# A change to a kernel

A Trainium2 kernel in raw Bass. Each change is traced through the code before it is run; then its result is given, and at the end why.

## The inputs

From the reference program:

~~~python
kernel_name = 'mk_xattn_ffn_d2_seqx_r8_28faa9'
~~~

The reference program's inputs, by name, type and shape:

~~~text
x: float32 [4, 512, 128]
ctx_1024: float32 [4, 77, 128]
mask_BxSxS2_ik0: int32 [4, 512, 77]
L0_xattn_fm_w: float32 [8, 8]
L0_xattn_fm_b: float32 [8]
L0_xattn_fc_w: float32 [128, 256]
L0_xattn_fc_b: float32 [128]
L0_ffn_gate_W: float32 [128, 8]
L0_ffn_W1: float32 [8, 128, 64]
L0_ffn_b1: float32 [8, 64]
L0_ffn_W2: float32 [8, 64, 128]
L0_ffn_b2: float32 [8, 128]
L0_ffn_Ws1: float32 [128, 64]
L0_ffn_bs1: float32 [64]
L0_ffn_Ws2: float32 [64, 128]
L0_ffn_bs2: float32 [128]
L0_ffn_route_scale: float32 []
L1_xattn_Wq: float32 [128, 128]
L1_xattn_bq: float32 [128]
L1_xattn_Wk: float32 [128, 128]
L1_xattn_bk: float32 [128]
L1_xattn_Wv: float32 [128, 128]
L1_xattn_bv: float32 [128]
L1_xattn_Wo: float32 [128, 128]
L1_xattn_bo: float32 [128]
L1_ffn_gate_w: float32 [8, 128]
L1_ffn_gate_up_w: float32 [8, 1024, 128]
L1_ffn_down_w: float32 [8, 128, 512]
~~~

## The kernel

This version passes the check below. Parts that the changes do not touch are left out, as marked.

~~~python
from contextlib import ExitStack
import concourse.bass as bass
from concourse import mybir
F32 = mybir.dt.float32
F32R = mybir.dt.float32r
BF16 = mybir.dt.bfloat16
I32 = mybir.dt.int32
ALU = mybir.AluOpType
ACT = mybir.ActivationFunctionType
AX = mybir.AxisListType
P = 128
NB, SEQ, D = 4, 512, 128
NI = SEQ // P
KEYS = 77
HEADS, HD, FD = 16, 8, 16
GH = 4
NG = HEADS // GH
GK = GH * KEYS
R = P // GH
E0, H0 = 8, 64
E1, F1 = 8, 512
NT = NB * NI
CH = 2
ROWS = NT * P
NBLK = CH * NT + E1 - 1
EPS = 1e-5
BIG = 3.0e38
SCALE = float(D) ** -0.5
UNUSED = -1.0e4
RING = 4
STEPS = NB * NG
def maxima(G, part):
    if part == 2:
        return [(NB - 1, n) for n in range(NI)] if G == 2 * NG - 1 else []
    if G < 2 * NG:
        b, n = G // NG + 1, NI * (G % NG) + 2 * part
    elif G < 3 * NG - 1:
        b, n = NB - 1, NI * (G % NG + 1) + 2 * part
    else:
        return []
    return [(b, n), (b, n + 1)]
TURN_MAX = {NG - 1: 1, 2 * NG - 1: 2, 3 * NG - 2: 3}
TURN_KEYS = {2: 1, NG: 2, 2 * NG + 1: 3}
TURN_XN = {1: 2, NG + 1: 3}
EARLY = 2
ACT_APPLY = ((3, 0), (3, 1))
GR = 32
FC_ROW = 3 * E0 + 1
BR = 3 * GR
HOT_POOL = range(18, 23)
HOT_ACT = range(23, 32)
AHEAD = 2
ACT_Y = 1
RING_D = 4
HOT_ORDER = [0, 1, 23, 2, 3, 24, 4, 5, 18, 6, 7, 25, 8, 9, 26, 10, 11, 19, 12, 27, 13, 14, 28, 20, 15, 16, 29, 17, 21, 30, 31, 22]
XR = 4
UNROLL = 8
PACK = 6
LOOP0 = 4
LOOP1 = LOOP0 + (NBLK - 1 - LOOP0) // UNROLL * UNROLL
LAST_Y = NBLK - 3
def two_layer_kernel(nc, A, out):
    with ExitStack() as ctx:
        def sem(name):
            return ctx.enter_context(nc.semaphore(name))
        def sb(name, shape, dt=F32, at=ctx):
            return at.enter_context(nc.sbuf_tensor(name, shape, dt))
        ps = ctx.enter_context(nc.psum_tensor("ps", [P, 8, 512], F32))
        bank = [ps[:, i, :] for i in range(8)]
        x = sb("x", [P, NB, NI, D])
        xn = sb("xn", [P, NB, NI, D])
        xnT = sb("xnT", [P, NB, SEQ])
        stats = sb("stats", [P, NB, NI, 6])
        mv = sb("mv", [P, NB, NI, 2])
        rstd = sb("rstd", [P, NB, NI])
        ident = sb("ident", [P, P])
        identb = sb("identb", [P, P], BF16)
        neghalf = sb("neghalf", [P, NI])
        bo = sb("bo", [P, D])
        pack1 = sb("pack1", [P, E0 * H0 + H0 + E0 + 4 * D + 4])
        W1 = pack1[:, 0:E0 * H0]
# ... lines 82 to 123 left out
        oT = sb("oT", [P, 2, SEQ], at=l0)
        ctxT = sb("ctxT", [P, NB * KEYS], at=l0)
        pack0 = sb("pack0", [P, P + 2 + GH], at=l0)
        Wz = pack0[:, 0:P]
        fmb = pack0[:, P:P + 1]
        sgn = pack0[:, P + 1:P + 2]
        maskJ = pack0[:, P + 2:P + 2 + GH]
        bz = sb("bz", [P, 1], at=l0)
        warm = sb("warm", [P, 1], at=l0)
        KT = sb("KT", [P, NB * KEYS], at=l0)
        VT = sb("VT", [P, NB * KEYS], at=l0)
        mx = sb("mx", [P, 2, NI, HEADS], at=l0)
        mT = sb("mT", [HEADS, 2, SEQ], at=l0)
        rec = sb("rec", [P, 2, NI, GH], at=l0)
        on = sb("on", [P, 2, NI, HEADS * FD], at=l0)
        onT = sb("onT", [P, NI, 2, P], at=l0)
        l0.close()
        mlp = ExitStack()
        hraw = sb("hraw", [P, 2, SEQ], at=mlp)
        hg = sb("hg", [P, 2, 4, SEQ], at=mlp)
        hs = sb("hs", [P, 2, SEQ // 2], at=mlp)
        gT3 = sb("gT3", [BR, NB, SEQ], BF16, at=mlp)
        mlp.close()
        r_hot = sb("r_hot", [P, CH * NT, P], BF16)
        dist = sb("dist", [P, RING_D, P], BF16)
        b_hot = sb("b_hot", [P, CH * NT, NBLK], BF16)
        gl = sb("gl", [P, 2, F1])
        hh = sb("hh", [P, 2, F1])
        hhT = sb("hhT", [P, 2, 4, P])
        xg = sb("xg", [P, XR, D])
        xghi = sb("xghi", [P, 2, P], F32R)
        xglo = sb("xglo", [P, 2, P], F32R)
        yb = sb("yb", [P, 2, D])
        yl = sb("yl", [P, 3, D])
        m_kq = sb("m_kq", [1, NBLK * E1])
        scm = sb("scm", [P, 2, NI])
        shift = sb("shift", [P, 2, NI])
        nmean = sb("nmean", [P, NI])
        nmr = sb("nmr", [P, 2, NB, NI])
        pr = sb("pr", [P, NB, NI, KEYS])
        prT = sb("prT", [KEYS, 2, SEQ])
        srec = sb("srec", [P, 2, NI])
        uphi = sb("uphi", [P, E1 * 2 * F1], F32R)
        dnT = sb("dnT", [P, E1 * F1])
        onehot = sb("onehot", [P, CH, NT, E1])
        wgt = sb("wgt", [P, CH, NT])
        cnt = sb("cnt", [P, NT + 1, E1], BF16)
        lower = sb("lower", [P, P], BF16)
        onesb = sb("onesb", [P, P], BF16)
        before = sb("before", [P, E1, E1])
        iota_k = sb("iota_k", [P, NBLK])
        iota_kb = sb("iota_kb", [P, NBLK], BF16)
        iota_r = sb("iota_r", [P, P], BF16)
        token = sb("token", [P, CH * NT])
        minus = sb("minus", [P, CH * NT])
        pad_row = sb("pad_row", [P, NBLK])
        m_ni = sb("m_ni", [P, 2, E1], I32)
        m_bb = sb("m_bb", [P, E1])
        m_ce = sb("m_ce", [P, E1])
        m_lt = sb("m_lt", [P, E1, E1])
        m_at = sb("m_at", [P, NT, E1])
        m_pos = sb("m_pos", [P, CH * NT])
        m_posi = sb("m_posi", [P, 3, CH * NT], I32)
        m_posf = sb("m_posf", [P, CH * NT])
        m_blk = sb("m_blk", [P, CH * NT], BF16)
        m_pe = sb("m_pe", [P, CH, NT, E1])
        m_k = m_kq[0:1, :].rearrange("p (k e) -> p k e", e=E1)
        m_kf = sb("m_kf", [1, NBLK])
        blk_e = sb("blk_e", [1, NBLK], I32)
        m_pack = sb("m_pack", [1, NBLK])
        blk_es = sb("blk_es", [1, NBLK + PACK], I32)
        used = sb("used", [1, 1], I32)
        row_i = sb("row_i", [P, 4, NBLK], I32)
        row_f = sb("row_f", [P, NBLK])
        src_row = sb("src_row", [P, NBLK], I32)
        dst_row = sb("dst_row", [P, NBLK], I32)
        yc = [xn[:, :, :, :], xnT[:, :, :].rearrange("p b (i d) -> p b i d", i=NI)]
        xn_dram = nc.dram_tensor("xn_dram", (ROWS, D), F32, kind="Internal").ap()
        y_dram = nc.dram_tensor("y_dram", (CH * ROWS + NBLK * P, D), F32, kind="Internal").ap()
        XT3 = (5, 0, 5, 0)
        def load_sem(name):
            return sem("ld_" + name)
        ld_x = [load_sem(f"x{b}") for b in range(NB)]
        ld_l0, ld_ctx, ld_w, ld_small, ld_mask = (load_sem(n) for n in ("l0", "ctx", "w", "small", "mask"))
        ld_up = [load_sem(f"up{e}") for e in range(E1)]
        ld_dn = [load_sem(f"dn{e}") for e in range(E1)]
        stored = sem("stored")
        pool_ident, pool_const, pool_moe, pool_mask, pool_pad, pool_kb = (
            sem("pool_" + n) for n in ("ident", "const", "moe", "mask", "pad", "kb"))
        pool_rstd, pool_bias = sem("pool_rstd"), sem("pool_bias")
        dve_route = sem("dve_route")
        dve_zero, pool_zero, pool_qh = sem("dve_zero"), sem("pool_zero"), sem("pool_qh")
        dve_link = sem("dve_link")
        dve_bz, pe_kz, act_kst, pe_vt, act_vx = (sem(n) for n in ("dve_bz", "pe_kz", "act_kst", "pe_vt", "act_vx"))
        pe_fold, dve_fold = sem("pe_fold"), sem("dve_fold")
        dve_mv, dve_xn, pe_xT, xT_ready = sem("dve_mv"), sem("dve_xn"), sem("pe_xT"), sem("act_xT")
        pe_z, act_qs = sem("pe_z"), sem("act_qs")
        pe_max, dve_max, pe_nmT, act_mT = (sem(n) for n in ("pe_max", "dve_max", "pe_nmT", "act_mT"))
        shifted = [[sem(f"shifted{h}{g}") for g in range(NG)] for h in range(2)]
        pe_sc, act_ex, pe_av, act_oT, pe_T, dve_on, pe_onT, act_onT, pe_fc = (
            sem(n) for n in ("pe_sc", "act_ex", "pe_av", "act_oT", "pe_T", "dve_on", "pe_onT", "act_onT", "pe_fc"))
        dve_x = sem("dve_x")
        pe_lg, act_lg, dve_g, pe_gT, dve_gT, pe_G, pe_h, act_h, dve_hg, pe_y = (
            sem(n) for n in ("pe_lg", "act_lg", "dve_g", "pe_gT", "dve_gT", "pe_G", "pe_h", "act_h", "dve_hg", "pe_y"))
        pe_s1, dve_s1, act_s1, pe_pT, act_pT, pe_o1 = (sem(n) for n in ("pe_s1", "dve_s1", "act_s1", "pe_pT", "act_pT", "pe_o1"))
        xn2_ready = [[sem(f"xn{k}{b}") for b in range(NB)] for k in (2, 3)]
        act_hi, dve_lo = sem("act_hi"), sem("dve_lo")
        dve_cnt, pe_rank, dve_hot, pe_inv, dve_idx = (sem(n) for n in ("dve_cnt", "pe_rank", "dve_hot", "pe_inv", "dve_idx"))
        pe_xg, dve_xg, pe_up, act_gl, dve_h, pe_hT, act_hT, pe_y1, dve_y1 = (
            sem(n) for n in ("pe_xg", "dve_xg", "pe_up", "act_gl", "dve_h", "pe_hT", "act_hT", "pe_y1", "dve_y1"))
        dve_posf, dve_bhot, dve_rhot, pool_rhot, act_rhot, act_dist, dve_src = (
            sem(n) for n in ("dve_posf", "dve_bhot", "dve_rhot", "pool_rhot", "act_rhot", "act_dist", "dve_src"))
        xn_stored = sem("xn_stored")
        gathered = [sem(f"gathered{r}") for r in range(XR)]
        scattered = [sem("scattered0"), sem("scattered1")]
        y_loaded = [[sem(f"y_loaded{c}{b}") for b in range(NB)] for c in range(CH)]
        act_y, act_y1, dve_y, dve_out = sem("act_y"), sem("act_y1"), sem("dve_y"), sem("dve_out")
        x_dram = A["x"].rearrange("b (p i) d -> b p i d", p=P)
        out_dram = out.rearrange("b (p i) d -> b p i d", p=P)
        mask_dram = A["mask_BxSxS2_ik0"].rearrange("b (p i) k -> b p i k", p=P)
        xn_rows = xn_dram.rearrange("(p n) d -> p n d", p=P)
        y_rows = y_dram[0:CH * ROWS, :].rearrange("(p c n) d -> p c n d", p=P, c=CH)
        def row(name):
            return A[name].rearrange("(a n) -> a n", a=1)
        def col(name):
            return A[name].rearrange("(n a) -> n a", a=1)
        def everywhere(name, n=P):
            return A[name].partition_broadcast(n)
        block = ctx.enter_context(nc.Block())
        N_SMALL = 8
        @block.sync
        def _(sp):
            sp.dma_start(x[:, 0, 0:2, :], x_dram[0][:, 0:2, :]).then_inc(ld_x[0], 16)
            sp.dma_start(x[:, 0, 2:4, :], x_dram[0][:, 2:4, :]).then_inc(ld_x[0], 16)
            sp.dma_start(pack0[:, :], A["pack0"]).then_inc(ld_l0, 16)
            sp.dma_start(ctxT[:, :], A["ctx_1024"]).then_inc(ld_ctx, 16)
            for b in range(1, NB):
# ... lines 261 to 271 left out
            def up_weights(e):
                sp.dma_start(uplo[:, 2 * F1 * e:2 * F1 * (e + 1)].bitcast(F32), A["up"][e]).then_inc(ld_up[e], 16)
# ... lines 274 to 290 left out
            sp.wait_ge(dve_hot, 1)
            filled = sp.value_load(used[0:1, 0:1], min_val=CH * NT, max_val=NBLK)
            sp.wait_ge(scattered[0], (filled + 1) // 2 * 16)
            sp.wait_ge(scattered[1], filled // 2 * 16)
            for b in range(NB):
                for c in range(CH):
                    sp.dma_start(yc[c][:, b, :, :], y_rows[:, c, b * NI:(b + 1) * NI, :]).then_inc(y_loaded[c][b], 16)
            for b in range(NB):
# ... lines 299 to 302 left out
            sp.wait_ge(stored, 16 * NB)
        def wide(ap, *shape):
            return ap.to_broadcast(list(shape))
        @block.gpsimd
        def _(g):
            link = [0]
            def ordered(ins):
                link[0] += 1
                ins.then_inc(pool_const, 1)
                g.wait_ge(pool_const, link[0])
            def band(t, pattern, mult, width, base=0):
                ordered(g.affine_select(out=t, in_=t, compare_op=ALU.is_ge, fill=0.0, base=base,
                                        pattern=pattern, channel_multiplier=mult))
                ordered(g.affine_select(out=t, in_=t, compare_op=ALU.is_ge, fill=0.0, base=width - 1 - base,
                                        pattern=[[-s, n] for s, n in pattern], channel_multiplier=-mult))
            def layernorm_rstd(k, b):
                g.wait_ge(dve_mv, k * NB + b + 1)
                ordered(g.tensor_scalar(rstd[:, b, :], mv[:, b, :, 1], EPS, None, ALU.add))
                power = g.tensor_tensor(rstd[:, b, :], rstd[:, b, :], neghalf[:, :], ALU.pow)
                if (k, b) in ACT_APPLY:
                    ordered(power)
                    ordered(g.tensor_scalar(nmean[:, :], mv[:, b, :, 0], -1.0, None, ALU.mult))
                    g.tensor_tensor(nmr[:, k - 2, b, :], nmean[:, :], rstd[:, b, :], ALU.mult).then_inc(pool_rstd, 1)
                else:
                    power.then_inc(pool_rstd, 1)
# ... lines 328 to 333 left out
            def spread_keys(b, g0, g1):
                n = g1 - g0
                g.tensor_tensor(kb[:, b, g0:g1, :].bitcast(F32R).rearrange("p g (j k) -> p g j k", j=GH),
                                wide(kst[:, g0:g1, b * KEYS:(b + 1) * KEYS].unsqueeze(2), P, n, GH, KEYS),
                                wide(maskJ[:, :].unsqueeze(1).unsqueeze(3), P, n, GH, KEYS), ALU.mult).then_inc(pool_kb, 1)
            def round_queries(b, q):
                if b >= 2:
                    g.wait_ge(pe_max, HEADS * (b - 1))
                g.wait_ge(act_qs, NG * b + q + 1)
                g.tensor_copy(qh[:, b % 2, q, :], qs[:, b, q, :]).then_inc(pool_qh, 1)
# ... lines 344 to 358 left out
            spread_keys(3, 0, NG)
            ordered(g.iota(iota8[:, :, :], pattern=[[0, NT], [-1, E0]], base=E0, channel_multiplier=0,
                           allow_small_or_imprecise_dtypes=True))
            for part in range(3):
                ordered(g.memset(selGt[:, part, :], 1.0))
                band(selGt[:, part, :], [[1, 4 * P]], -H0, H0, base=H0 * E0 * part)
            ordered(g.tensor_tensor(selGt[:, 0, :], selGt[:, 0, :], selGt[:, 1, :], ALU.add))
            ordered(g.tensor_tensor(selGt[:, 0, :], selGt[:, 0, :], selGt[:, 2, :], ALU.add))
# ... lines 367 to 386 left out
            g.memset(Vo[:, :, D:D + 1], 1.0).then_inc(pool_moe, 1)
            layernorm_rstd(1, 0)
            layernorm_rstd(1, 1)
            g.wait_ge(dve_fold, 4)
            g.tensor_tensor(maskb[:, :, :].rearrange("p b (i k) -> p b i k", i=NI),
                            maskb[:, :, :].rearrange("p b (i k) -> p b i k", i=NI),
                            wide(keyc[:, :].rearrange("p (b i k) -> p b i k", b=NB, i=1), P, NB, NI, KEYS), ALU.add)\
                .then_inc(pool_mask, 1)
            for b in range(2, NB):
                layernorm_rstd(1, b)
            def const(t, value=None, **iota):
                if value is not None:
                    ordered(g.memset(t, value))
                else:
                    ordered(g.iota(t, allow_small_or_imprecise_dtypes=True, **iota))
            const(lower[:, :], 1.0)
            ordered(g.affine_select(out=lower[:, :], in_=lower[:, :], compare_op=ALU.is_gt, fill=0.0, base=0,
                                    pattern=[[1, P]], channel_multiplier=-1))
            const(onesb[:, :], 1.0)
            const(cnt[:, NT, :], 0.0)
            const(before[:, :, :], 1.0)
            ordered(g.affine_select(out=before[:, :, :], in_=before[:, :, :], compare_op=ALU.is_gt, fill=0.0, base=0,
                                    pattern=[[1, E1], [-1, E1]], channel_multiplier=0))
            const(iota_k[:, :], pattern=[[1, NBLK]], base=0, channel_multiplier=0)
            const(iota_r[:, :], pattern=[[1, P]], base=0, channel_multiplier=0)
            const(iota_kb[:, :], pattern=[[1, NBLK]], base=0, channel_multiplier=0)
            const(token[:, 0:1], pattern=[[0, 1]], base=P, channel_multiplier=1)
            ordered(g.tensor_scalar(token[:, 0:1], token[:, 0:1], 1.0 / 64, None, ALU.mult))
            for w in (1, 2, 4, 8, 16):
                ordered(g.tensor_scalar(token[:, w:2 * w], token[:, 0:w], float(2 ** w), None, ALU.mult))
            ordered(g.tensor_scalar(minus[:, :], token[:, :], -1.0, None, ALU.mult))
            g.iota(pad_row[:, :], pattern=[[P, NBLK]], base=CH * ROWS, channel_multiplier=1,
                   allow_small_or_imprecise_dtypes=True).then_inc(pool_pad, 1)
            for b in range(NB):
                layernorm_rstd(2, b)
            for b in range(NB):
                layernorm_rstd(3, b)
            def gather(k):
                if k >= XR:
                    g.wait_ge(pe_xg, k - XR + 1)
                g.indirect_dma_start(xg[:, k % XR, :], None, xn_dram,
                                     bass.IndirectOffsetOnAxis(ap=src_row[:, k:k + 1], axis=0)).then_inc(gathered[k % XR], 16)
            def scatter(k):
                if k >= LAST_Y:
                    g.wait_ge(act_y1, k - LAST_Y + 1)
                else:
                    g.wait_ge(dve_y1, k + 1)
                g.indirect_dma_start(y_dram, bass.IndirectOffsetOnAxis(ap=dst_row[:, k:k + 1], axis=0),
                                     yl[:, k - LAST_Y, :] if k >= LAST_Y else yb[:, k % 2, :], None).then_inc(scattered[k % 2], 16)
            g.wait_ge(dve_posf, 1)
            for n in HOT_POOL:
                g.tensor_scalar(r_hot[:, n, :], iota_r[:, :], m_posf[:, n:n + 1], token[:, n:n + 1],
                                ALU.is_equal, ALU.mult).then_inc(pool_rhot, 1)
            g.wait_ge(dve_src, 1)
            g.wait_ge(xn_stored, 16 * NB)
            for k in range(NBLK):
                gather(k)
                if k == XR + 2:
                    g.wait_ge(dve_idx, 1)
                if k >= XR + 2:
                    scatter(k - XR - 2)
            for k in range(NBLK - XR - 2, NBLK):
                scatter(k)
        @block.vector
        def _(v):
            link = [0]
            routed = [0]
            def step(ins):
                if routed[0]:
                    routed[0] += 1
                    ins.then_inc(dve_route, 1)
                else:
                    link[0] += 1
                    ins.then_inc(dve_link, 1)
            def settle():
                if routed[0] > 1:
                    v.wait_ge(dve_route, routed[0] - 1)
                else:
                    v.wait_ge(dve_link, link[0])
# ... lines 466 to 475 left out
            def layernorm_apply(k, b):
                v.wait_ge(pool_rstd, k * NB + b + 1)
                for i in range(NI):
                    v.tensor_scalar(xn[:, b, i, :], x[:, b, i, :], mv[:, b, i, 0:1], rstd[:, b, i:i + 1],
                                    ALU.subtract, ALU.mult).then_inc(dve_xn if k < 2 else xn2_ready[k - 2][b], 1)
            def first_best(t0, t1, src, best, onehot_):
                t, n = slice(t0, t1), t1 - t0
                def w(i):
                    return wide(r_m[:, i, t].unsqueeze(2), P, n, E0)
                step(v.tensor_reduce(r_m[:, best, t], src[:, t, :], AX.X, ALU.max))
                settle()
# ... lines 487 to 494 left out
            def second_best(t0, t1):
                t = slice(t0, t1)
                step(v.scalar_tensor_tensor(out=r_a[:, t, :], in0=r_o1[:, t, :], scalar=-BIG, in1=r_s[:, t, :],
                                            op0=ALU.mult, op1=ALU.add))
                settle()
                first_best(t0, t1, r_a, 2, r_o2)
            def best_weights(t0, t1):
                m, t = r_m, slice(t0, t1)
                step(v.tensor_tensor(m[:, 4, t], m[:, 0, t], m[:, 2, t], ALU.add))
                settle()
                step(v.reciprocal(m[:, 5, t], m[:, 4, t]))
                settle()
                step(v.tensor_tensor(m[:, 0, t], m[:, 0, t], m[:, 5, t], ALU.mult))
                step(v.tensor_tensor(m[:, 2, t], m[:, 2, t], m[:, 5, t], ALU.mult))
                settle()
            def max_of(b, n):
                g, i = divmod(n, NI)
                v.wait_ge(pe_max, HEADS * b + n + 1)
                if n == 0 and b >= 2:
                    v.wait_ge(pe_nmT, NG + b - 2)
                v.tensor_reduce(mx[:, b % 2, i, GH * g:GH * g + GH],
                                bank[4 + n % 2][:, 0:GK].rearrange("p (j k) -> p j k", j=GH), AX.X, ALU.max).then_inc(dve_max, 1)
            def normalise(G):
# ... lines 518 to 524 left out
                v.tensor_tensor(on[:, b % 2, :, GH * FD * g:GH * FD * (g + 1)].rearrange("p i (j f) -> p i j f", j=GH),
                                o[:, :, :, 0:FD], wide(rec[:, G % 2, :, :].unsqueeze(3), P, NI, GH, FD),
                                ALU.mult).then_inc(dve_on, 1)
            def fold(n):
                v.wait_ge(pe_fold, n + 1)
                if n < 2:
                    v.tensor_scalar((KT, VT)[n][:, :], bank[4][:, 0:NB * KEYS], bqkv[:, 1 + n:2 + n], None, ALU.add).then_inc(dve_fold, 1)
                elif n < 4:
                    v.tensor_copy((keyA, keyc)[n - 2][:, :], bank[4][:, 0:NB * KEYS]).then_inc(dve_fold, 1)
                else:
                    v.wait_ge(ld_small, 16 * N_SMALL)
                    v.tensor_tensor(Vo[:, :, 0:D], bank[4][0:KEYS, :].rearrange("k (b d) -> k b d", b=NB),
                                    wide(bo[0:KEYS, :].unsqueeze(1), KEYS, NB, D), ALU.add).then_inc(dve_fold, 1)
            def gate_scores(part, t0, t1):
                t = slice(t0, t1)
                v.wait_ge(act_lg, part + 1)
                step(v.tensor_scalar(r_s[:, t, :], r_s[:, t, :], 1.0, None, ALU.add))
                settle()
                step(v.reciprocal(r_s[:, t, :], r_s[:, t, :]))
                settle()
                step(v.tensor_scalar(r_s[:, t, :], r_s[:, t, :], route_scale[:, 0:1], None, ALU.mult))
                settle()
            def gate_parts(t0, t1):
                t, n = slice(t0, t1), t1 - t0
                step(v.tensor_tensor(r_o1[:, t, :], r_o1[:, t, :], wide(r_m[:, 0, t].unsqueeze(2), P, n, E0), ALU.mult))
                step(v.tensor_tensor(r_o2[:, t, :], r_o2[:, t, :], wide(r_m[:, 2, t].unsqueeze(2), P, n, E0), ALU.mult))
                settle()
                step(v.tensor_tensor(g3r[:, t, :], r_o1[:, t, :], r_o2[:, t, :], ALU.add))
# ... lines 553 to 561 left out
                settle()
                v.tensor_copy(g3[:, t, 1:3, 0:3 * E0], wide(g3[:, t, 0:1, 0:3 * E0], P, n, 2, 3 * E0)).then_inc(dve_g, 1)
            def attention_out(b):
                v.wait_ge(pe_fc, b + 1)
                v.tensor_tensor(x[:, b, :, :].rearrange("p i d -> p (i d)"), bank[0 if b == NB - 2 else 7],
                                x[:, b, :, :].rearrange("p i d -> p (i d)"), ALU.add).then_inc(dve_x, 1)
                v.wait_ge(dve_x, b + 1)
                layernorm_stats(b)
# ... lines 570 to 611 left out
            def copy_gates(b):
                v.wait_ge(pe_gT, b + 1)
                v.tensor_copy(gT3[:, b, :], bank[7 if b >= 2 else 5].bitcast(BF16)[0:BR, 0:SEQ]).then_inc(dve_gT, 1)
            def gated(b, c):
                n = 4 * b + c
                if c == 0 and b >= 2:
                    v.wait_ge(pe_y, b - 1)
                v.wait_ge(act_h, 5 * b + c + 1)
                v.wait_ge(pe_G, n + 1)
                v.tensor_tensor(hg[:, b % 2, c, :], hraw[:, n % 2, :], bank[3 + n % 2], ALU.mult).then_inc(dve_hg, 1)
            def moe_out(b):
                v.wait_ge(pe_y, b + 1)
                xs = x[:, b, :, :].rearrange("p (a i) d -> p a (i d)", a=2)
                v.tensor_tensor(xs, ps[:, 5:7, 0:2 * D], xs, ALU.add).then_inc(dve_x, 1)
                v.wait_ge(dve_x, NB + b + 1)
                layernorm_stats(b)
            def low_weights(e):
                cols = slice(2 * F1 * e, 2 * F1 * (e + 1))
                v.wait_ge(act_hi, e + 1)
                v.tensor_tensor(uplo[:, cols], uplo[:, cols].bitcast(F32), uphi[:, cols].bitcast(F32), ALU.subtract)\
                    .then_inc(dve_lo, 1)
# ... lines 633 to 673 left out
            def softmax_shift(b):
                v.wait_ge(pe_s1, b + 1)
                if b >= 2:
                    v.wait_ge(act_s1, NI * (b - 1))
                step(v.tensor_reduce(scm[:, b % 2, :], bank[1 + b % 2][:, 0:NI * KEYS].rearrange("p (i k) -> p i k", i=NI),
                                     AX.X, ALU.max))
                settle()
                v.tensor_scalar(shift[:, b % 2, :], scm[:, b % 2, :], -BIG / 2, -SCALE, ALU.max, ALU.mult).then_inc(dve_s1, 1)
# ... lines 682 to 716 left out
            settle()
            step(v.tensor_tensor(r_a[:, :, :], lg, wide(r_m[:, 0, :].unsqueeze(2), P, NT, E1), ALU.subtract))
            settle()
            def chosen(src, onehot_):
                step(v.scalar_tensor_tensor(out=r_b[:, :, :], in0=src, scalar=0.0, in1=iota8[:, :, :],
                                            op0=ALU.is_equal, op1=ALU.mult))
                settle()
                step(v.tensor_reduce(r_m[:, 1, :], r_b[:, :, :], AX.X, ALU.max))
                settle()
                step(v.tensor_tensor(onehot_[:, :, :], r_b[:, :, :], wide(r_m[:, 1, :].unsqueeze(2), P, NT, E1), ALU.is_equal))
                settle()
            chosen(r_a[:, :, :], r_o1)
# ... lines 729 to 732 left out
            v.wait_ge(dve_g, EARLY + 2)
            step(v.tensor_tensor(r_s[:, :, :], r_a[:, :, :], wide(r_m[:, 2, :].unsqueeze(2), P, NT, E1), ALU.subtract))
            settle()
            chosen(r_s[:, :, :], r_o2)
# ... lines 737 to 739 left out
            v.wait_ge(act_lg, EARLY + 2)
            step(v.tensor_scalar(r_m[:, 4, :], r_m[:, 3, :], 1.0, None, ALU.add))
            settle()
            step(v.reciprocal(wgt[:, 0, :], r_m[:, 4, :]))
# ... lines 744 to 746 left out
            v.wait_ge(pool_pad, 1)
            v.wait_ge(pe_rank, 1)
            step(v.tensor_scalar(m_ni[:, 0, :], rank[:, NT, :], float(P - 1), None, ALU.add))
            settle()
            step(v.tensor_scalar(m_ni[:, 1, :], m_ni[:, 0, :], 7, None, ALU.logical_shift_right))
            settle()
            step(v.tensor_tensor(m_lt[:, :, :], wide(m_ni[:, 1, :].unsqueeze(1), P, E1, E1), before[:, :, :], ALU.mult))
            settle()
            step(v.tensor_reduce(m_bb[:, :], m_lt[:, :, :], AX.X, ALU.add))
            settle()
            step(v.tensor_tensor(m_ce[:, :], m_bb[:, :], m_ni[:, 1, :], ALU.add))
            step(v.scalar_tensor_tensor(out=m_at[:, :, :], in0=wide(m_bb[:, :].unsqueeze(1), P, NT, E1), scalar=float(P),
                                        in1=rank[:, 0:NT, :], op0=ALU.mult, op1=ALU.add))
            settle()
            step(v.tensor_tensor(m_pe[:, :, :, :], onehot[:, :, :, :], wide(m_at[:, :, :].unsqueeze(1), P, CH, NT, E1), ALU.mult))
            settle()
            step(v.tensor_reduce(m_pos[:, :].rearrange("p (c t) -> p c t", c=CH), m_pe[:, :, :, :], AX.X, ALU.add))
            settle()
            step(v.tensor_copy(m_posi[:, 0, :], m_pos[:, :]))
            settle()
            step(v.tensor_scalar(m_posi[:, 1, :], m_posi[:, 0, :], P - 1, None, ALU.bitwise_and))
            step(v.tensor_scalar(m_posi[:, 2, :], m_posi[:, 0, :], 7, None, ALU.logical_shift_right))
            settle()
            v.tensor_copy(m_posf[:, :], m_posi[:, 1, :]).then_inc(dve_posf, 1)
            step(v.tensor_copy(m_blk[:, :], m_posi[:, 2, :]))
            settle()
            v.tensor_tensor(b_hot[:, :, :], wide(m_blk[:, :].unsqueeze(2), P, CH * NT, NBLK),
                            wide(iota_kb[:, :].unsqueeze(1), P, CH * NT, NBLK), ALU.is_equal).then_inc(dve_bhot, 1)
            v.wait_ge(dve_posf, 1)
            for n in range(HOT_POOL[0]):
                v.tensor_scalar(r_hot[:, n, :], iota_r[:, :], m_posf[:, n:n + 1], token[:, n:n + 1],
                                ALU.is_equal, ALU.mult).then_inc(dve_rhot, 1)
            step(v.tensor_tensor(m_k[:, :, :], wide(m_ce[0:1, :].unsqueeze(1), 1, NBLK, E1),
                                 wide(iota_k[0:1, :].unsqueeze(2), 1, NBLK, E1), ALU.is_le))
            settle()
            step(v.tensor_reduce(m_kf[:, :], m_k[:, :, :], AX.X, ALU.add))
            v.wait_ge(pe_inv, 1)
            found = bank[5][:, 0:NBLK]
            bits = found.bitcast(I32)
            high, low, dhigh, dlow = (row_i[:, i, :] for i in range(4))
            step(v.tensor_scalar(high, bits, 12, (P - 1) * NT, ALU.logical_shift_right, ALU.bitwise_and))
            step(v.tensor_scalar(low, bits, 23, NT - 1, ALU.logical_shift_right, ALU.bitwise_and))
            settle()
            v.tensor_tensor(src_row[:, :], high, low, ALU.bitwise_or).then_inc(dve_src, 1)
            settle()
            step(v.tensor_scalar(m_kf[:, :], m_kf[:, :], float(E1 - 1), None, ALU.min))
            settle()
            step(v.tensor_copy(blk_e[:, :], m_kf[:, :]))
            step(v.tensor_copy(used[:, :], m_ce[0:1, E1 - 1:E1]))
            end = NBLK - PACK + 3
            body = slice(LOOP0, end)
            step(v.tensor_copy(m_pack[:, body], m_kf[:, LOOP0 - 2:end - 2]))
            for j in range(1, PACK):
                settle()
                step(v.scalar_tensor_tensor(out=m_pack[:, body], in0=m_kf[:, LOOP0 - 2 + j:end - 2 + j],
                                            scalar=float(E1 ** j), in1=m_pack[:, body], op0=ALU.mult, op1=ALU.add))
            settle()
            v.tensor_copy(blk_es[:, body], m_pack[:, body]).then_inc(dve_hot, 1)
            step(v.tensor_scalar(dhigh, bits, 11, (P - 1) * CH * NT, ALU.logical_shift_right, ALU.bitwise_and))
            step(v.tensor_scalar(dlow, bits, 23, CH * NT - 1, ALU.logical_shift_right, ALU.bitwise_and))
            step(v.scalar_tensor_tensor(out=row_f[:, :], in0=found, scalar=0.0, in1=pad_row[:, :], op0=ALU.is_equal, op1=ALU.mult))
            settle()
# ... lines 809 to 811 left out
            def split_xg(k, s):
                v.wait_ge(pe_xg, k + 1)
                v.tensor_copy(xghi[:, s, :], bank[7][:, 0:P]).then_inc(dve_xg, 1)
                v.wait_ge(dve_xg, 2 * k + 1)
                v.tensor_tensor(xglo[:, s, :], bank[7][:, 0:P], xghi[:, s, :].bitcast(F32), ALU.subtract).then_inc(dve_xg, 1)
            def gate_up(k, s, first=False):
                v.wait_ge(act_gl, k + 1)
                if not first:
                    v.wait_ge(pe_hT, k - 1)
                v.tensor_tensor(hh[:, s, :], gl[:, s, :], bank[2 + s], ALU.mult).then_inc(dve_h, 1)
            def copy_y(k, s, first=False):
                v.wait_ge(pe_y1, k + 1)
                if not first:
                    v.wait_ge(scattered[s], 8 * k - 8 * s)
                v.tensor_copy(yb[:, s, :], bank[6][:, 0:D]).then_inc(dve_y1, 1)
            def block_step(k, s, first=False):
                split_xg(k + 1, 1 - s)
                copy_y(k - 2, s, first)
                gate_up(k, s)
# ... lines 831 to 842 left out
            def first_rows(b):
                v.wait_ge(y_loaded[0][b], 16)
                for i in range(NI):
                    v.scalar_tensor_tensor(out=x[:, b, i, :], in0=yc[0][:, b, i, :], scalar=wgt[:, 0, b * NI + i:b * NI + i + 1],
                                           in1=x[:, b, i, :], op0=ALU.mult, op1=ALU.add).then_inc(dve_y, 1)
# ... lines 848 to 866 left out
        def _(s):
            def copy_xT(k, b, src):
                s.wait_ge(pe_xT, k * NB + b + 1)
                s.activation(xnT[:, b, :], src, ACT.Copy).then_inc(xT_ready, 1)
            s.wait_ge(ld_l0, 16)
            s.activation(warm[:, 0:1], fmb, ACT.Exp)
            s.wait_ge(dve_bz, 1)
            s.wait_ge(pe_kz, 1)
            def keys(g):
                s.activation(kst[:, g, 0:NB * KEYS], bank[3 + g][:, 0:NB * KEYS], ACT.Exp, bias=bz[:, 0:1], scale=sgn)\
                    .then_inc(act_kst, 1)
            def copy_vx(b):
                s.wait_ge(pe_vt, b + 1)
                s.activation(Vx[0:KEYS, b, :], bank[6 if b == 0 else 7][0:KEYS, :], ACT.Copy).then_inc(act_vx, 1)
            def queries(b, g0, n):
                s.wait_ge(pe_z, b + 1)
                s.activation(qs[:, b, g0:g0 + n, :], ps[:, g0:g0 + n, :], ACT.Exp, bias=bz[:, 0:1], scale=sgn).then_inc(act_qs, n)
            def copy_mT0(g):
                s.wait_ge(pe_nmT, g + 1)
                if g >= 2:
                    s.wait_ge(shifted[0][g - 2], 16)
                s.activation(mT[0:GH, g % 2, :], bank[7][0:GH, :], ACT.Copy, scale=-1.0).then_inc(act_mT, 1)
            def copy_mT(b):
                s.wait_ge(pe_nmT, NG + b)
                if b <= 2:
                    s.wait_ge(shifted[0][NG - 1 if b == 1 else NG - 2], 16)
                s.activation(mT[:, b % 2, :], bank[4][0:HEADS, :], ACT.Copy, scale=-1.0).then_inc(act_mT, 1)
            def copy_oT(G):
                s.wait_ge(pe_av, G + 1)
                if G >= 2:
                    s.wait_ge(pe_T, G - 1)
                s.activation(oT[:, G % 2, :], bank[6], ACT.Copy).then_inc(act_oT, 1)
            def copy_onT(b, pair):
                s.wait_ge(pe_onT, b * NI + 2 * pair + 2)
                s.activation(onT[:, 2 * pair:2 * pair + 2, :, :].rearrange("p i a t -> p (i a t)"),
                             bank[7], ACT.Copy).then_inc(act_onT, 2)
            for g in range(NG - 1):
                keys(g)
# ... lines 905 to 916 left out
            def gate_exp(part, t0, t1):
                s.wait_ge(pe_lg, part + 1)
                s.activation(r_s[:, t0:t1, :],
                             bank[5 if part < EARLY else 0][:, t0 * E0:t1 * E0].rearrange("p (i e) -> p i e", i=t1 - t0),
                             ACT.Exp, scale=-1.0).then_inc(act_lg, 1)
            for G in range(STEPS):
                b, g = divmod(G, NG)
# ... lines 924 to 929 left out
                if G < STEPS:
                    for h in range(2):
# ... lines 932 to 935 left out
                        if p >= RING:
                            s.wait_ge(pe_av, (p - RING) // 2 + 1)
                        s.activation(ex[0:KEYS, p % RING, :, :], ps[0:KEYS, 2 * h:2 * h + 2, :], ACT.Exp, scale=SCALE).then_inc(act_ex, 1)
                if G < 2:
                    copy_mT0(2 + G)
# ... lines 941 to 959 left out
            def high_weights(e):
                cols = slice(2 * F1 * e, 2 * F1 * (e + 1))
                s.wait_ge(ld_up[e], 16)
                s.activation(uphi[:, cols], uplo[:, cols].bitcast(F32), ACT.Copy).then_inc(act_hi, 1)
            def gelu0(b, c):
                n = 5 * b + c
# ... lines 966 to 989 left out
            def softmax_exp(b):
                s.wait_ge(dve_s1, b + 1)
                for i in range(NI):
                    s.activation(pr[:, b, i, :], bank[1 + b % 2][:, i * KEYS:(i + 1) * KEYS], ACT.Exp,
                                 bias=shift[:, b % 2, i:i + 1], scale=SCALE).then_inc(act_s1, 1)
            def normalised(k, b):
                s.wait_ge(pool_rstd, k * NB + b + 1)
                for i in range(NI):
                    s.activation(xn[:, b, i, :], x[:, b, i, :], ACT.Identity, bias=nmr[:, k - 2, b, i:i + 1],
                                 scale=rstd[:, b, i:i + 1]).then_inc(xn2_ready[k - 2][b], 1)
            def copy_probs(b):
                s.wait_ge(pe_pT, b + 1)
                if b >= 2:
                    s.wait_ge(pe_o1, b - 1)
                s.activation(prT[:, b % 2, :], bank[3][0:KEYS, :], ACT.Copy).then_inc(act_pT, 1)
            copy_xT(2, 0, bank[0])
            high_weights(6)
# ... lines 1007 to 1015 left out
            copy_probs(2)
            softmax_exp(3)
            copy_probs(3)
            normalised(3, 0)
            normalised(3, 1)
            copy_xT(3, 0, bank[XT3[0]])
            copy_xT(3, 1, bank[XT3[1]])
            copy_xT(3, 2, bank[XT3[2]])
            copy_xT(3, 3, bank[XT3[3]])
            s.wait_ge(dve_g, EARLY + 2)
            s.activation(r_m[:, 3, :], r_m[:, 2, :], ACT.Exp).then_inc(act_lg, 1)
            def distance(i):
                n = HOT_ACT[i]
                if i >= RING_D:
                    s.wait_ge(act_rhot, i - RING_D + 1)
                s.activation(dist[:, i % RING_D, :], iota_r[:, :], ACT.Square, bias=m_posf[:, n:n + 1], scale=-1.0).then_inc(act_dist, 1)
            def hot_rows(i):
                n = HOT_ACT[i]
                s.wait_ge(act_dist, i + 1)
                s.activation(r_hot[:, n, :], dist[:, i % RING_D, :], ACT.Relu, bias=token[:, n:n + 1], scale=minus[:, n:n + 1])\
                    .then_inc(act_rhot, 1)
            s.wait_ge(pool_pad, 1)
            s.wait_ge(dve_posf, 1)
            for i in range(len(HOT_ACT) + AHEAD):
                if i < len(HOT_ACT):
                    distance(i)
                if i >= AHEAD:
                    hot_rows(i - AHEAD)
            def gelu(k, s_, first=False):
                s.wait_ge(pe_up, k + 1)
                if not first:
                    s.wait_ge(dve_h, k - 1)
                s.activation(gl[:, s_, :], bank[s_], ACT.Gelu).then_inc(act_gl, 1)
            def copy_hT(k, s_, first=False):
                s.wait_ge(pe_hT, k + 1)
                if not first:
                    s.wait_ge(pe_y1, k - 1)
                s.activation(hhT[:, s_, :, :].rearrange("p c t -> p (c t)"), bank[4], ACT.Copy).then_inc(act_hT, 1)
            gelu(0, 0, first=True)
            for k in range(1, LOOP0):
                gelu(k, k % 2, first=k < 2)
                copy_hT(k - 1, (k - 1) % 2, first=k < 3)
            with s.Fori(LOOP0, LOOP1, UNROLL) as k0:
                for j in range(UNROLL):
                    gelu(k0 + j, j % 2)
                    copy_hT(k0 + j - 1, 1 - j % 2)
            def last_y(k):
                s.wait_ge(pe_y1, k + 1)
                s.activation(yl[:, k - LAST_Y, :], bank[6][:, 0:D], ACT.Copy).then_inc(act_y1, 1)
            for k in range(LOOP1, NBLK):
                gelu(k, k % 2)
                copy_hT(k - 1, (k - 1) % 2)
            last_y(LAST_Y)
# ... lines 1069 to 1072 left out
            for b in range(ACT_Y, NB):
                s.wait_ge(y_loaded[1][b], 16)
                for i in range(NI):
                    s.activation(yc[1][:, b, i, :], yc[1][:, b, i, :], ACT.Copy,
                                 scale=wgt[:, 1, b * NI + i:b * NI + i + 1]).then_inc(act_y, 1)
        @block.tensor
        def _(pe):
            def mm(out_, lhsT, rhs, start=True, stop=True):
                return pe.matmul(out_, lhsT, rhs, start=start, stop=stop, skip_group_check=True)
            def transpose_xn(k, b, dst):
                for i in range(NI):
                    if k < 2:
                        pe.wait_ge(dve_xn, (k * NB + b) * NI + i + 1)
                    else:
                        pe.wait_ge(xn2_ready[k - 2][b], i + 1)
                    ins = pe.transpose(dst[:, i * P:(i + 1) * P], xn[:, b, i, :], ident[:, :])
                ins.then_inc(pe_xT, 1)
            def spread(src, cols, n, bank0):
                for g in range(NG):
                    ins = mm(bank[bank0 + g][:, 0:n], Wz[R * g:R * g + R, :], src[R * g:R * g + R, cols])
                return ins
            def turn_keys(b, dst):
                for g in range(NG):
                    ins = pe.transpose(dst[0:KEYS, g * P:(g + 1) * P], kst[:, g, b * KEYS:(b + 1) * KEYS], ident[:, :])
                ins.then_inc(pe_vt, 1)
            def queries(b):
                pe.wait_ge(xT_ready, b + 1)
                if b == 1:
                    pe.wait_ge(act_qs, NG)
                elif b >= 2:
                    pe.wait_ge(act_ex, 2 * (NG * (b - 2) + 3))
                spread(xnT[:, b, :], slice(0, SEQ), SEQ, 0).then_inc(pe_z, 1)
            def fill(n, to=7):
                for _ in range(n):
                    mm(bank[to], identb[:, :], wide(identb[:, :].unsqueeze(1), P, 4, P))
            def max_job(b, n):
                g, i = divmod(n, NI)
# ... lines 1110 to 1121 left out
            def turn_max0(g):
                pe.wait_ge(dve_max, NI * (g + 1))
                if g >= 1:
                    pe.wait_ge(act_mT, g)
                for i in range(NI):
                    ins = pe.transpose(bank[7][0:GH, i * P:(i + 1) * P], mx[:, 0, i, GH * g:GH * g + GH], ident[:, :])
                ins.then_inc(pe_nmT, 1)
            def turn_max(b):
                pe.wait_ge(dve_max, HEADS * (b + 1))
                for i in range(NI):
                    ins = pe.transpose(bank[4][0:HEADS, i * P:(i + 1) * P], mx[:, b % 2, i, :], ident[:, :])
                ins.then_inc(pe_nmT, 1)
# ... lines 1134 to 1176 left out
            def turn_on(b, pair, dst):
                for i in range(2):
                    for a in range(2):
                        at = (2 * i + a) * P
                        ins = pe.transpose(dst[:, at:at + P], on[:, b % 2, 2 * pair + i, a * P:(a + 1) * P], ident[:, :])
                ins.then_inc(pe_onT, 2)
            def project(b, dst):
                pe.wait_ge(ld_w, 16)
                pe.wait_ge(pool_bias, 1)
                pe.wait_ge(act_onT, (b + 1) * NI)
                for i in range(NI):
                    for a in range(2):
                        mm(dst[:, i * D:(i + 1) * D], onT[:, i, a, :], fcT[:, a, :], a == 0, False)
                    ins = mm(dst[:, i * D:(i + 1) * D], wide(onecol[:, 0:1], BR, P), b2s[:, :], False, True)
                ins.then_inc(pe_fc, 1)
            def gate_logits(b, last, dst):
                pe.wait_ge(ld_small, 16 * N_SMALL)
                pe.wait_ge(xT_ready, NB + b + 1)
                for i in range(NI):
                    at = (b * NI + i) * E0
                    ins = mm(dst[:, at:at + E0], xnT[:, b, i * P:(i + 1) * P], gate0)
                if last:
                    ins.then_inc(pe_lg, 1)
            def fold(n):
# ... lines 1201 to 1209 left out
                elif n == 3:
                    ins = mm(bank[4][:, 0:NB * KEYS], wide(bqkv[:, 0:1], P, P), KT[:, :])
                else:
                    for b in range(NB):
# ... lines 1214 to 1406 left out
            def mask1(b):
                pe.wait_ge(pool_mask, 1)
                if b < 2:
                    pe.wait_ge(act_h, 5 * NB)
                else:
                    pe.wait_ge(act_s1, NI * (b - 1))
                mm(bank[1 + b % 2][:, 0:NI * KEYS], ident[:, :], maskb[:, b, :], True, False)
            def scores1(b):
                pe.wait_ge(xT_ready, 2 * NB + b + 1)
                for i in range(NI):
                    o = bank[1 + b % 2][:, i * KEYS:(i + 1) * KEYS]
                    ins = mm(o, xnT[:, b, i * P:(i + 1) * P], keyA[:, b * KEYS:(b + 1) * KEYS], False, True)
                ins.then_inc(pe_s1, 1)
            def turn_xn2(b):
                pe.wait_ge(xT_ready, 2 * NB + b)
                transpose_xn(2, b, bank[0])
# ... lines 1423 to 1440 left out
            def turn_xn3(b):
                if b >= 2:
                    pe.wait_ge(xT_ready, 3 * NB + b - 1)
                transpose_xn(3, b, bank[XT3[b]])
            def expert_logits(b):
                pe.wait_ge(xT_ready, 3 * NB + b + 1)
                for i in range(NI):
                    at = (b * NI + i) * E1
                    ins = mm(bank[4][:, at:at + E1], xnT[:, b, i * P:(i + 1) * P], gate1)
                if b == NB - 1:
                    ins.then_inc(pe_lg, 1)
# ... lines 1452 to 1477 left out
            turn_xn3(1)
            expert_logits(0)
            fill(2, to=3)
            turn_xn3(2)
            expert_logits(1)
            turn_xn3(3)
            expert_logits(2)
            expert_logits(3)
            fill(3, to=3)
            pe.wait_ge(dve_x, 3 * NB)
            pe.wait_ge(pool_pad, 1)
            for n in range(2, 10, 2):
                pe.wait_ge(dve_route, n)
                fill(2, to=3)
            pe.wait_ge(dve_cnt, 1)
            rank = bank[6][:, 0:(NT + 1) * E1]
            mm(rank, lower[:, :], cnt[:, :, :].rearrange("p t e -> p (t e)"), True, False)
            for t in range(NT):
                left = NT - t
                ins = mm(rank[:, (t + 1) * E1:].rearrange("p (t e) -> p t e", e=E1), onesb[:, :],
                         wide(cnt[:, t:t + 1, :], P, left, E1), False, t == NT - 1)
            ins.then_inc(pe_rank, 1)
            for n in range(17, 27, 2):
                pe.wait_ge(dve_route, n)
                fill(2, to=3)
            fill(3, to=3)
            pe.wait_ge(dve_bhot, 1)
            for n in HOT_ORDER:
                if n in HOT_ACT:
                    pe.wait_ge(act_rhot, n - HOT_ACT[0] + 1)
                elif n in HOT_POOL:
                    pe.wait_ge(pool_rhot, n - HOT_POOL[0] + 1)
                else:
                    pe.wait_ge(dve_rhot, n + 1)
                ins = mm(bank[5][:, 0:NBLK], r_hot[:, n, :], b_hot[:, n, :], n == HOT_ORDER[0], n == HOT_ORDER[-1])
                if n in HOT_ORDER[3:-4:4]:
                    fill(1, to=3)
            ins.then_inc(pe_inv, 1)
            fill(3, to=3)
            pe.wait_ge(dve_src, 1)
            fill(9, to=3)
            def turn_xg(k, r, first=False):
                pe.wait_ge(gathered[r], (k - r) * (16 // XR) + 16)
                if not first:
                    pe.wait_ge(dve_xg, 2 * k)
                pe.transpose(bank[7][:, 0:P], xg[:, r, :], ident[:, :]).then_inc(pe_xg, 1)
            def experts(k):
                packed = pe.value_load(blk_es[0:1, bass.ds(k, 1)], min_val=0, max_val=E1 ** PACK - 1)
                return [((packed // E1 ** j) % E1) * F1 for j in range(PACK)]
            def up(k, s, e, first=False):
                pe.wait_ge(dve_xg, 2 * k + 2)
                if not first:
                    pe.wait_ge(dve_h, k - 1)
                for a in range(2):
                    o = bank[2 * a + s]
                    cols = bass.ds(e * 2 + a * F1, F1)
                    mm(o, xghi[:, s, :], uphi[:, cols], True, False)
                    mm(o, xghi[:, s, :], uplo[:, cols], False, False)
                    ins = mm(o, xglo[:, s, :], uphi[:, cols], False, True)
                ins.then_inc(pe_up, 1)
            def turn_h(k, s, first=False):
                pe.wait_ge(dve_h, k + 1)
                if not first:
                    pe.wait_ge(act_hT, k)
                for c in range(4):
                    ins = pe.transpose(bank[4][:, c * P:(c + 1) * P], hh[:, s, c * P:(c + 1) * P], ident[:, :])
                ins.then_inc(pe_hT, 1)
# ... lines 1545 to 1553 left out
            def block_step(k, j, e, e2, first=False):
                s = j % 2
                up(k, s, e)
                turn_xg(k + 1, (j + 1) % XR)
                down(k - 2, s, e2, first)
                turn_h(k - 1, 1 - s)
# ... lines 1560 to 1599 left out
_INS = ["x", "ctx_1024", "mask_BxSxS2_ik0", "L0_ffn_Ws2", "L0_ffn_bs1", "L0_ffn_route_scale", "L1_xattn_bo"]
def _packed(a):
# ... lines 1602 to 1619 left out
    pack2 = _np.concatenate([
        a["L1_xattn_Wq"], a["L1_xattn_Wk"].T, a["L1_xattn_Wv"].T, a["L1_xattn_Wo"].T,
        a["L0_xattn_fc_w"].T.reshape(2, P, D).transpose(1, 0, 2).reshape(P, 2 * D), a["L1_ffn_gate_w"].T,
        a["L1_xattn_bq"][:, None], a["L1_xattn_bk"][:, None], a["L1_xattn_bv"][:, None]], axis=1)
    pack3 = _np.zeros((3, GR, D), _np.float32)
    for t in range(3):
# ... lines 1626 to 1631 left out
def kernel(**inputs):
# ... lines 1633 to 1642 left out
    for name, a in laid.items():
# ... lines 1644 to 1647 left out
        aps[name] = nc.dram_tensor(f"in_{name}_dram", a.shape, _mybir.dt.from_np(a.dtype), kind="ExternalInput").ap()
    out = nc.dram_tensor("out_0_dram", (NB, SEQ, D), F32, kind="ExternalOutput").ap()
# ... lines 1650 to 1653 left out
~~~

## The check

Each version is built for the chip and then run in the instruction-level simulator with its race detector on. The run must end, and the outputs must be finite and agree with the reference within bounds. A version can fail by a data race, a semaphore race, a deadlock, NaN or inf, wrong values, a read of memory that it has not written, or a refusal by the build. The simulator fills memory that was never written with NaN and refuses most reads of bytes that still belong to an earlier tile.

## Change 1, to the kernel above

~~~diff
--- before.py
+++ after.py
@@ -47,12 +47,12 @@
 GR = 32
 FC_ROW = 3 * E0 + 1
 BR = 3 * GR
-HOT_POOL = range(18, 23)
-HOT_ACT = range(23, 32)
+HOT_POOL = range(21, 27)
+HOT_ACT = range(27, 32)
 AHEAD = 2
 ACT_Y = 1
 RING_D = 4
-HOT_ORDER = [0, 1, 23, 2, 3, 24, 4, 5, 18, 6, 7, 25, 8, 9, 26, 10, 11, 19, 12, 27, 13, 14, 28, 20, 15, 16, 29, 17, 21, 30, 31, 22]
+HOT_ORDER = [0, 1, 2, 3, 4, 5, 6, 7, 8, 21, 22, 27, 23, 9, 10, 28, 11, 12, 24, 13, 14, 29, 15, 25, 16, 17, 30, 18, 26, 19, 31, 20]
 XR = 4
 UNROLL = 8
 PACK = 6
@@ -176,6 +176,8 @@
         iota_r = sb("iota_r", [P, P], BF16)
         token = sb("token", [P, CH * NT])
         minus = sb("minus", [P, CH * NT])
+        pcol = sb("pcol", [P, 1])
+        b_one = sb("b_one", [P, CH * NT, NBLK], BF16)
         pad_row = sb("pad_row", [P, NBLK])
         m_ni = sb("m_ni", [P, 2, E1], I32)
         m_bb = sb("m_bb", [P, E1])
@@ -231,6 +233,7 @@
         dve_cnt, pe_rank, dve_hot, pe_inv, dve_idx = (sem(n) for n in ("dve_cnt", "pe_rank", "dve_hot", "pe_inv", "dve_idx"))
         pe_xg, dve_xg, pe_up, act_gl, dve_h, pe_hT, act_hT, pe_y1, dve_y1 = (
             sem(n) for n in ("pe_xg", "dve_xg", "pe_up", "act_gl", "dve_h", "pe_hT", "act_hT", "pe_y1", "dve_y1"))
+        act_bhot = sem("act_bhot")
         dve_posf, dve_bhot, dve_rhot, pool_rhot, act_rhot, act_dist, dve_src = (
             sem(n) for n in ("dve_posf", "dve_bhot", "dve_rhot", "pool_rhot", "act_rhot", "act_dist", "dve_src"))
         xn_stored = sem("xn_stored")
@@ -410,8 +413,8 @@
             const(iota_k[:, :], pattern=[[1, NBLK]], base=0, channel_multiplier=0)
             const(iota_r[:, :], pattern=[[1, P]], base=0, channel_multiplier=0)
             const(iota_kb[:, :], pattern=[[1, NBLK]], base=0, channel_multiplier=0)
-            const(token[:, 0:1], pattern=[[0, 1]], base=P, channel_multiplier=1)
-            ordered(g.tensor_scalar(token[:, 0:1], token[:, 0:1], 1.0 / 64, None, ALU.mult))
+            const(pcol[:, :], pattern=[[0, 1]], base=P, channel_multiplier=1)
+            const(token[:, 0:1], 1.0 / 64)
             for w in (1, 2, 4, 8, 16):
                 ordered(g.tensor_scalar(token[:, w:2 * w], token[:, 0:w], float(2 ** w), None, ALU.mult))
             ordered(g.tensor_scalar(minus[:, :], token[:, :], -1.0, None, ALU.mult))
@@ -435,7 +438,7 @@
                                      yl[:, k - LAST_Y, :] if k >= LAST_Y else yb[:, k % 2, :], None).then_inc(scattered[k % 2], 16)
             g.wait_ge(dve_posf, 1)
             for n in HOT_POOL:
-                g.tensor_scalar(r_hot[:, n, :], iota_r[:, :], m_posf[:, n:n + 1], token[:, n:n + 1],
+                g.tensor_scalar(r_hot[:, n, :], iota_r[:, :], m_posf[:, n:n + 1], 2.0 ** n / 64,
                                 ALU.is_equal, ALU.mult).then_inc(pool_rhot, 1)
             g.wait_ge(dve_src, 1)
             g.wait_ge(xn_stored, 16 * NB)
@@ -770,11 +773,11 @@
             v.tensor_copy(m_posf[:, :], m_posi[:, 1, :]).then_inc(dve_posf, 1)
             step(v.tensor_copy(m_blk[:, :], m_posi[:, 2, :]))
             settle()
-            v.tensor_tensor(b_hot[:, :, :], wide(m_blk[:, :].unsqueeze(2), P, CH * NT, NBLK),
+            v.tensor_tensor(b_one[:, :, :], wide(m_blk[:, :].unsqueeze(2), P, CH * NT, NBLK),
                             wide(iota_kb[:, :].unsqueeze(1), P, CH * NT, NBLK), ALU.is_equal).then_inc(dve_bhot, 1)
             v.wait_ge(dve_posf, 1)
             for n in range(HOT_POOL[0]):
-                v.tensor_scalar(r_hot[:, n, :], iota_r[:, :], m_posf[:, n:n + 1], token[:, n:n + 1],
+                v.tensor_scalar(r_hot[:, n, :], iota_r[:, :], m_posf[:, n:n + 1], 2.0 ** n / 64,
                                 ALU.is_equal, ALU.mult).then_inc(dve_rhot, 1)
             step(v.tensor_tensor(m_k[:, :, :], wide(m_ce[0:1, :].unsqueeze(1), 1, NBLK, E1),
                                  wide(iota_k[0:1, :].unsqueeze(2), 1, NBLK, E1), ALU.is_le))
@@ -1039,6 +1042,9 @@
             for i in range(len(HOT_ACT) + AHEAD):
                 if i < len(HOT_ACT):
                     distance(i)
+                if i == AHEAD + 1:
+                    s.wait_ge(dve_bhot, 1)
+                    s.activation(b_hot[:, :, :], b_one[:, :, :], ACT.Copy, scale=pcol[:, 0:1]).then_inc(act_bhot, 1)
                 if i >= AHEAD:
                     hot_rows(i - AHEAD)
             def gelu(k, s_, first=False):
@@ -1501,7 +1507,7 @@
                 pe.wait_ge(dve_route, n)
                 fill(2, to=3)
             fill(3, to=3)
-            pe.wait_ge(dve_bhot, 1)
+            pe.wait_ge(act_bhot, 1)
             for n in HOT_ORDER:
                 if n in HOT_ACT:
                     pe.wait_ge(act_rhot, n - HOT_ACT[0] + 1)
@@ -1510,7 +1516,7 @@
                 else:
                     pe.wait_ge(dve_rhot, n + 1)
                 ins = mm(bank[5][:, 0:NBLK], r_hot[:, n, :], b_hot[:, n, :], n == HOT_ORDER[0], n == HOT_ORDER[-1])
-                if n in HOT_ORDER[3:-4:4]:
+                if n in HOT_ORDER[15:-8:4]:
                     fill(1, to=3)
             ins.then_inc(pe_inv, 1)
             fill(3, to=3)
~~~

### Trace

**1. Hunks in order.**
- Constants: `HOT_POOL` becomes 21..26, `HOT_ACT` 27..31, and `HOT_ORDER` is a new list of columns.
- Buffers: `pcol` is [P,1] F32 and `b_one` is [P,32,39] BF16. They are placed after `minus`, so `pad_row` and later buffers move.
- Semaphore `act_bhot` is added.
- GpSimd: `pcol` takes the iota P+p. `token[:,0:1]` becomes the constant 1/64.
- GpSimd and Vector `r_hot`: the second scalar becomes the immediate `2.0 ** n / 64`.
- Vector: the is_equal result goes to `b_one` and still increments `dve_bhot`.
- Scalar: at `i == AHEAD + 1` it waits for `dve_bhot` and writes `b_hot` from `b_one` scaled by `pcol`, then increments `act_bhot`.
- Tensor: the wait moves to `act_bhot`, and the fill slice changes to `[15:-8:4]`.

**2. Is `HOT_ORDER` still a permutation matched to the waits?**
Counting: 0..8 gives 9 entries; 21, 22, 27, 23 gives 13; 9, 10, 28 gives 16; 11, 12, 24 gives 19; 13, 14, 29 gives 22; 15, 25, 16, 17, 30 gives 27; 18, 26, 19, 31, 20 gives 32. Columns 0..20, 21..26 and 27..31 each appear once, and ascend within their producer.
Vector runs `range(HOT_POOL[0])`, 21 increments, and column 20 waits for 21. GpSimd gives 6 and column 26 waits for 26-21+1=6. Scalar gives 5 and column 31 waits for 31-27+1=5. All waits are reachable and each stands for its own column. The start flag falls on column 0 and the stop flag on column 20.

**3. Does the encoding survive?**
Before, `token[p,n]` was (128+p)/64·2^n and `b_hot` was 0 or 1. Now `r_hot` holds 2^n/64 and `b_hot` holds 0 or 128+p. Both forms give (128+p)·2^n/64 as the product.
In bf16, 128..255 needs eight significant bits, which fits exactly, and every 2^n/64 is a power of two, up to 2^25. For n=0, p=0 the product is 2.0, with exponent field 128. For n=31, p=127 it is 255·2^25, with exponent field 159. `bits >> 23 & 31` gives 0 and 31. The mantissa's top seven bits are p, as `high` expects. Each (row, block) cell has at most one hit, so the fp32 sum is that product or 0, and `found == 0` still marks padding.

**4. Scalar's columns 27..31.**
`distance` writes `Square(m_posf - iota_r)`, which is 0 on a hit and at least 1 elsewhere. `hot_rows` computes `Relu(minus*dist + token)`. The token chain starts with `const(token[:, 0:1], 1.0 / 64)`, and `token[:, w:2*w]` multiplies by 2^w, giving 2^n/64. `minus` is its negative. A hit gives token; a distance of 1 gives exactly 0; a greater distance is negative and clipped. The factor 128+p is applied once, through `b_hot`, so these columns agree with the immediate-based ones.

**5. `pcol` before its first read.**
`const(pcol[:, :], pattern=[[0, 1]], base=P, channel_multiplier=1)` is an ordered instruction. `pad_row` follows it and increments `pool_pad`. Scalar has `s.wait_ge(pool_pad, 1)` before the loop, so the scale is written before it is read. A per-partition pointer scale with `ACT.Copy` already occurs in the printed `yc[1]` code. The Trainium skill's ScalarE page allows a [128,1] scale operand.

**6. Scalar's loop by hand, trips 0 to 6.**
i=0: distance(0). i=1: distance(1). i=2: distance(2), then hot_rows(0), which makes `act_rhot` 1. i=3: distance(3), then the wait for `dve_bhot` and the `b_hot` write, then hot_rows(1). i=4: distance(4) waits for `act_rhot` 1 before reusing slot 0, then hot_rows(2). i=5: hot_rows(3). i=6: hot_rows(4) waits for `act_dist` 5.
Could the added wait form a cycle? Between `dve_posf` and `dve_bhot`, Vector runs only the `m_blk` copy, its `settle()` and the comparison; none waits for Scalar. Vector does wait for `pe_inv` later, but `dve_bhot` is already issued by then. Tensor waits for `act_bhot`, which depends only on these. No cycle forms.

**7. `b_one` and `b_hot` hazards.**
Vector is the only writer of `b_one`. Its completion increment is `dve_bhot`, and Scalar waits for it. Scalar is the only writer of `b_hot`, and Tensor has `pe.wait_ge(act_bhot, 1)` before the first matmul, with no other printed reader. The write is attached to its own increment, so completion is what Tensor sees.
`b_hot` sits in space shared with the closed `mlp` buffers. From the common base, `r_hot` takes 8192 bytes and `dist` 1024, so `b_hot` spans 9216..11712, inside the old `hg` (4096..20480). Can Scalar's write meet a late `hg` read? Tensor's reads end in `pe_y`; Vector waits for `pe_y` in `moe_out`, and its `dve_bhot` comes afterwards, so the change of writer keeps the order.

**8. New addresses and space.**
`pcol`, `b_one` and the shifted names lie above the `uphi` and `dnT` allocations and might share bytes with tail `l0` buffers. `pcol` is written after `layernorm_rstd(1, b)` for b up to 3, which waits for `dve_mv`. Those statistics come from `attention_out`, after `pe_fc` of the last batch. The projection has then consumed `onT`, and the earlier attention buffers were consumed before it. The shifted `m_*` names are written later still by Vector. `uphi` and `dnT` precede the insertion and do not move. Growth is 32·39·2 = 2496 bytes plus 4, plus any padding; part of the allocation list is left out, so the total cannot be formed.

**9. r_hot boundaries and operands.**
Vector now writes columns 18..20, and GpSimd 21..26, after `dve_posf`. Column ranges are disjoint at 256 bytes each. Pointer scalar plus fp32 immediate is a legal mix, and no operand is in PSUM for GpSimd. `settle()` counts are unchanged because these writes never passed through `step`, so Tensor's `dve_route` waits still match.

**10. Fills.**
`HOT_ORDER[15:-8:4]` picks indices 15, 19 and 23: columns 28, 13 and 25. The fills go to bank 3, while the accumulation stays open in bank 5. By the skill's PSUM page a start clears only its own bank's bits, so the partial sum is kept.

**11. Weighing.**
No fault follows from the printed lines. The riskiest new access is Scalar's write of `b_hot` between Vector's `b_one` and Tensor's read. It is closed by `s.wait_ge(dve_bhot, 1)` and `pe.wait_ge(act_bhot, 1)`, and `pool_pad` covers `pcol`. The arithmetic is exact. The remaining doubt is left-out allocation lines. The forecast is that the version passes.

Verdict before the run: it passes the check (chance of passing: 93 in 100).

### Result

The version passed the check. It also gave the right result on a Trainium2 chip.

## Why change 1 passed

A near version failed with a data race:

~~~text
RaceCondition: Single-core race (core 0)
WRITE(pcol) without proper synchronization with prior op WRITE(hg) which is DVE instruction #262, but this WRITE is only synchronized with DVE instructions through #256.
Prior Instruction I-1174 : DVE TensorTensor wait:S[pe_G]>=5 out=[dt.float32@hg_set+2048:[[4096, 128], [1, 512]]] in=[dt.float32@hraw_set:[[1024, 128], [1, 512]], dt.float32@ps_set+1536:[[4096, 128], [1, 512]]] op=AluOpType.mult  update:S[dve_hg]++1
Current Instruction I-331 :  PL Iota wait:S[pool_const]>=47 out=[dt.float32@pcol_set:[[1, 128], [1, 1]]] pattern=[[0, 1]] base=128 channel_multiplier=1  update:S[pool_const]++1
~~~

From that version to this one:

~~~diff
--- before.py
+++ after.py
@@ -148,6 +148,4 @@
         dist = sb("dist", [P, RING_D, P], BF16)
         b_hot = sb("b_hot", [P, CH * NT, NBLK], BF16)
-        b_one = sb("b_one", [P, CH * NT, NBLK], BF16)
-        pcol = sb("pcol", [P, 1])
         gl = sb("gl", [P, 2, F1])
         hh = sb("hh", [P, 2, F1])
@@ -179,4 +177,6 @@
         token = sb("token", [P, CH * NT])
         minus = sb("minus", [P, CH * NT])
+        pcol = sb("pcol", [P, 1])
+        b_one = sb("b_one", [P, CH * NT, NBLK], BF16)
         pad_row = sb("pad_row", [P, NBLK])
         m_ni = sb("m_ni", [P, 2, E1], I32)
~~~

The easiest place to break is the address of `pcol`. GpSimd writes it early, in `const(pcol[:, :], pattern=[[0, 1]], base=P, channel_multiplier=1)`. By then its latest printed wait on the layer norms is for `layernorm_rstd(1, b)`, so nothing orders it after the gated MLP.

In the near version `pcol` followed `b_hot` and `b_one`, over the closed `mlp` buffers. Counted unpadded from the common base:
- `r_hot` 8192, `dist` 1024, `b_hot` 2496 and `b_one` 2496 bytes put `pcol` at 14208.
- The blamed write `hg_set+2048` with 512 floats covers 4096+8192 = 12288 to 14336, which includes 14208.

The message agrees: the Iota is synchronized with DVE only through #256, while the `hg` multiply is #262.

Here `pcol = sb("pcol", [P, 1])` follows `minus`. The names from `gl` to `xg` alone carry the offset to 26048, and `xghi`, `uphi` (32768 bytes) and others follow. The `mlp` buffers end at 26624, so `pcol` shares no byte with them.

The rule, shown by the message, is that reused bytes need an order between the old access and the new write. `b_hot` still lies over `hg`, but Scalar writes it after `s.wait_ge(dve_bhot, 1)`, which Vector issues after its MLP work. `pool_pad` orders the read of `pcol`.

The trace in hindsight. The forecast was right. Steps 2 to 4 settle the permutation and encoding, and steps 6 and 7 the new wait and the `b_hot` handoff. Step 8 came nearest the decisive risk: it placed `pcol` above `uphi`, but asked only about "tail `l0` buffers" and did not say that this place clears the `mlp` buffers, which GpSimd's waits do not cover. Step 11 then ranked `b_hot` as riskiest and gave `pool_pad` for `pcol`; that semaphore orders the read and not the write against `hg`. Step 8's `l0` argument and its open space total rested on left-out allocation and statistics lines. The passed check settles that this layout fits and raised no race there; the chip run gave the right result.

To carry over. When a new buffer is written early by an engine that runs ahead, add up its byte offset against every closed buffer group below it, and check which accesses to those bytes that engine has really waited for.
